# A change to a kernel

A Trainium2 kernel in Tile for eight cores. Each change is traced through the code before it is run; then its result is given, and at the end why.

## The inputs

From the reference program:

~~~python
kernel_name = 'mk_seq_preln_d1_jaxref_r4_a5176c'
~~~

The reference program's inputs, by name, type and shape, before any split over the cores:

~~~text
L0_attn_x: bfloat16 [8, 512, 256]
L0_attn_qw: bfloat16 [256, 256]
L0_attn_qb: bfloat16 [256]
L0_attn_kw: bfloat16 [256, 256]
L0_attn_vw: bfloat16 [256, 256]
L0_attn_vb: bfloat16 [256]
L0_attn_ow: bfloat16 [256, 256]
L0_attn_ob: bfloat16 [256]
L0_attn_lna_w: bfloat16 [256]
L0_attn_lnb_w: bfloat16 [256]
L0_attn_lnc_w: bfloat16 [16]
L0_attn_lnd_w: bfloat16 [16]
L0_attn_lqw: bfloat16 [16, 16]
L0_attn_lqb: bfloat16 [16]
L0_attn_lkw: bfloat16 [16, 16]
L0_attn_lkb: bfloat16 [16]
L0_attn_lvw: bfloat16 [16, 16]
L0_attn_lvb: bfloat16 [16]
L0_ffn_router_weight: bfloat16 [32, 256]
L0_ffn_router_bias: bfloat16 [32]
L0_ffn_gate_w: bfloat16 [32, 128, 256]
L0_ffn_up_w: bfloat16 [32, 128, 256]
L0_ffn_down_w: bfloat16 [32, 256, 128]
L0_ffn_shared_gate_w: bfloat16 [256, 256]
L0_ffn_shared_up_w: bfloat16 [256, 256]
L0_ffn_shared_down_w: bfloat16 [256, 256]
~~~

## The kernel

This version passes the check below.

~~~python
from concourse import mybir
import concourse.bass as bass
BF = mybir.dt.bfloat16
F32 = mybir.dt.float32
ALU = mybir.AluOpType
ACTF = mybir.ActivationFunctionType
AX = mybir.AxisListType
EPS = 1e-5
def input_shard_spec():
    c8 = ("core_a", "core_b", "hbm")
    return {n: (c8, None, None) for n in ("L0_attn_x", "L0_ffn_gate_w", "L0_ffn_up_w", "L0_ffn_down_w")}
def kernel(tc, ins, outs):
    nc = tc.nc
    V, S, G, T, SP = nc.vector, nc.scalar, nc.gpsimd, nc.tensor, nc.sync
    I = {k.replace("L0_", ""): v for k, v in ins.items()}
    out = outs[0]
    x = I["attn_x"][0]
    groups = [list(range(8))]
    from contextlib import ExitStack
    with ExitStack() as es:
        cp = es.enter_context(tc.tile_pool(name="const", bufs=1))
        wk = es.enter_context(tc.tile_pool(name="work", bufs=1))
        fp = es.enter_context(tc.tile_pool(name="ffn", bufs=5))
        ps = es.enter_context(tc.tile_pool(name="psum", bufs=3, space=bass.MemoryType.PSUM))
        ps3 = es.enter_context(tc.tile_pool(name="psum3", bufs=2, space=bass.MemoryType.PSUM))
        ps1 = es.enter_context(tc.tile_pool(name="psum1", bufs=1, space=bass.MemoryType.PSUM))
        cnt = [0]
        def ct(shape, dt=F32, pool=cp):
            cnt[0] += 1
            return pool.tile(shape, dt, name=f"t{cnt[0]}", tag=f"t{cnt[0]}")
        def psg():
            return ps3.tile([128, 512], F32, name="psg", tag="g")
        def psw():
            return ps1.tile([128, 512], F32, name="psw", tag="w")
        turn = [0]
        def psgb():
            turn[0] += 1
            if turn[0] % 3 == 0:
                return ps1.tile([128, 1024], BF, name="pswb", tag="w")
            return ps3.tile([128, 1024], BF, name="psgb", tag="g")
        def psm():
            return ps.tile([128, 512], F32, name="psm", tag="m")
        def psmb():
            return ps.tile([128, 1024], BF, name="psmb", tag="m")
        I32 = mybir.dt.int32
        ET = mybir.EngineType
        obr = ct([128, 256], BF)
        SP.dma_start(out=obr[:], in_=I["attn_ob"][:].partition_broadcast(128))
        xs = ct([128, 4, 256], BF)
        SP.dma_start(out=xs[:], in_=x.rearrange("(j p) h -> p j h", p=128))
        gn, un, dn = ct([128, 4, 256], BF), ct([128, 4, 256], BF), ct([128, 4, 256], BF)
        SP.dma_start(out=gn[:], in_=I["ffn_gate_w"].rearrange("e i h -> i e h"))
        SP.dma_start(out=un[:], in_=I["ffn_up_w"].rearrange("e i h -> i e h"))
        SP.dma_start(out=dn[:].rearrange("p e (a i) -> p e a i", a=2), in_=I["ffn_down_w"].rearrange("e (p a) i -> p e a i", a=2))
        xa = ct([16, 256], BF)
        S.dma_start(out=xa[:], in_=x[0:16, :])
        rwn = ct([32, 256], BF)
        S.dma_start(out=rwn[:], in_=I["ffn_router_weight"][:, :])
        rbr = ct([128, 32], BF)
        S.dma_start(out=rbr[:], in_=I["ffn_router_bias"][:].partition_broadcast(128))
        nat = {}
        def lnat(n, eng):
            t = ct([128, 2, 256], BF)
            eng.dma_start(out=t[:], in_=I[n].rearrange("(k p) c -> p k c", p=128))
            nat[n] = t
        for n in ("attn_qw", "attn_kw", "attn_vw", "attn_ow", "ffn_shared_gate_w", "ffn_shared_up_w", "ffn_shared_down_w"):
            lnat(n, SP)
        ident = ct([128, 128], BF)
        G.memset(ident[:], 0.0)
        G.affine_select(out=ident[:], in_=ident[:], compare_op=ALU.not_equal, fill=1.0, base=0,
                        pattern=[[-1, 128]], channel_multiplier=1)
        l3 = ct([16, 53], BF)
        for i, n in enumerate(("lqw", "lkw", "lvw")):
            G.dma_start(out=l3[:, i * 16:(i + 1) * 16], in_=I["attn_" + n][:, :])
        for i, n in enumerate(("lqb", "lkb", "lvb", "lnc_w", "lnd_w")):
            G.dma_start(out=l3[:, 48 + i:49 + i], in_=I["attn_" + n][:].unsqueeze(1))
        vr = ct([4, 256], BF)
        for i, n in enumerate(("attn_lna_w", "attn_lnb_w", "attn_qb", "attn_vb")):
            G.dma_start(out=vr[i:i + 1, :], in_=I[n][:].unsqueeze(0))
        mask4 = ct([64, 4], BF)
        G.memset(mask4[:], 1.0)
        G.affine_select(out=mask4[:], in_=mask4[:], compare_op=ALU.is_ge, fill=0.0, base=0,
                        pattern=[[-16, 4]], channel_multiplier=1)
        G.affine_select(out=mask4[:], in_=mask4[:], compare_op=ALU.is_ge, fill=0.0, base=15,
                        pattern=[[16, 4]], channel_multiplier=-1)
        bones = ct([64, 4], BF)
        V.tensor_scalar(bones[:], mask4[:], 1.0 / 16, None, op0=ALU.mult)
        ones = ct([128, 128], BF)
        V.memset(ones[:], 1.0)
        mhalf = ct([128, 4], F32)
        V.memset(mhalf[:], -0.5)
        cmat = ct([64, 4, 16], BF)
        V.scalar_tensor_tensor(
            cmat[:], mask4[:].unsqueeze(2).to_broadcast([64, 4, 16]), -1.0 / 16,
            ident[0:64, 0:64].rearrange("p (h d) -> p h d", h=4), op0=ALU.mult, op1=ALU.add)
        rep = ct([16, 4, 16], BF)
        V.tensor_copy(rep[:], ident[0:16, 0:16].unsqueeze(1).to_broadcast([16, 4, 16]))
        dsel = ct([64, 16], F32)
        V.tensor_reduce(dsel[:], ident[0:64, 0:64].rearrange("p (h d) -> p d h", h=4), axis=AX.X, op=ALU.max)
        id2 = ct([16, 2, 16], BF)
        V.tensor_copy(id2[:], ident[0:16, 0:16].unsqueeze(1).to_broadcast([16, 2, 16]))
        ones16 = ct([16, 128], F32)
        V.memset(ones16[:], 1.0)
        tri = ct([128, 4, 4], F32)
        V.memset(tri[:], 0.0)
        for g_ in range(1, 4):
            V.memset(tri[:, g_, 0:g_], 1.0)
        qT = ct([64, 4, 32], F32)
        V.memset(qT[:], 0.0)
        qTb = ct([64, 4, 32], BF)
        V.memset(qTb[:], 0.0)
        kTb = ct([64, 4, 32], BF)
        V.memset(kTb[:], 0.0)
        msk4 = mask4[:].unsqueeze(2).to_broadcast([64, 4, 16])
        cm = cmat[:].rearrange("p h d -> p (h d)")
        id64 = ident[0:64, 0:64]
        def rsq(dst, src):
            n = src.shape[-1]
            G.tensor_tensor(dst, src, mhalf[0:src.shape[0], 0:n], op=ALU.pow)
        iof = ct([32, 32], F32)
        G.iota(iof[:], pattern=[[1, 32]], base=0, channel_multiplier=0, allow_small_or_imprecise_dtypes=True)
        ones_f = ct([32, 1], F32)
        V.memset(ones_f[:], 1.0)
        same = ct([32, 8, 2, 2], BF)
        G.affine_select(out=same[:].rearrange("p c g b -> p (c g b)"), in_=ones[0:32, 0:32], compare_op=ALU.is_gt, fill=0.0, base=0,
                        pattern=[[1, 32]], channel_multiplier=-1)
        gsel = ct([32, 2], BF)
        idr = ident[0:32, 0:32].rearrange("p (c g b) -> p g c b", c=8, g=2)
        with nc.allow_low_precision(reason="0/1 sums"):
            for g_ in range(2):
                V.tensor_reduce(gsel[:, g_:g_ + 1], idr[:, g_], axis=AX.XY, op=ALU.max)
        g16 = ct([32, 1], F32)
        V.tensor_scalar(g16[:], gsel[:, 1:2], 16.0, None, op0=ALU.mult)
        for g_ in range(2):
            V.tensor_scalar(same[:, :, g_, :], same[:, :, g_, :], gsel[:, g_:g_ + 1], None, op0=ALU.mult)
        cidx = ct([32, 1], BF)
        ioe = ct([32, 16], F32)
        G.iota(ioe[:], pattern=[[1, 16]], base=0, channel_multiplier=0, allow_small_or_imprecise_dtypes=True)
        ide = ct([32, 8, 2], F32)
        V.tensor_tensor(ide[:], idr[:, 0], idr[:, 1], op=ALU.add)
        V.tensor_tensor(ide[:].rearrange("p c b -> p (c b)"), ide[:].rearrange("p c b -> p (c b)"), ioe[:], op=ALU.mult)
        with nc.allow_low_precision(reason="integers below 16"):
            V.tensor_reduce(cidx[:], ide[:].rearrange("p c b -> p (c b)"), axis=AX.X, op=ALU.add)
        wall = [ct([128, 8, 1536], BF) for _ in range(2)]
        dall = ct([16, 8], F32)
        every = [ct([128, 8, 512], BF) for _ in range(2)]
        cc = es.enter_context(tc.collective(replica_groups=groups, shared_outs=[w_[:] for w_ in wall] + [dall[:]] + [e_[:] for e_ in every], sems=5))
        def gather(i, dst, src, pat="R p f -> S p R f"):
            inc = cc.remote_dma_broadcast_einops(dst[:], src[:], remote_sem=cc.sems[i], repeat=pat)
            cc.wait_inc(cc.sems[i], inc, acquire=[dst[:]])
        def own_stream():
            for q in range(2):
                mine = ct([128, 2, 768], BF)
                for b in range(2):
                    p_ = psgb()
                    for m, src in enumerate((gn, un, dn)):
                        for k in range(2):
                            T.transpose(p_[:, m * 256 + k * 128:m * 256 + (k + 1) * 128], src[:, 2 * q + b, k * 128:(k + 1) * 128], ident[:])
                    S.copy(mine[:, b, 0:512], p_[:, 0:512])
                    (S.copy if (q, b) != (0, 1) else V.tensor_copy)(mine[:, b, 512:768].rearrange("p (q a) -> p a q", a=2), p_[:, 512:768].rearrange("p (a q) -> p a q", a=2))
                    yield 0.75
                gather(q, wall[q], mine[:].rearrange("p b f -> p (b f)"))
        def route(lg, P, J, res):
            t_ = lambda shape, dt=F32: ct(shape, dt)
            th = t_([P, J, 32])
            S.activation(th[:], lg, ACTF.Tanh, scale=0.5)
            yield 0.45
            sf = t_([P, J, 4, 8])
            V.scalar_tensor_tensor(sf[:].rearrange("p j g e -> p j (g e)"), th[:], 0.5, rb5[0:P].unsqueeze(1).to_broadcast([P, J, 32]),
                                   op0=ALU.mult, op1=ALU.add)
            s = t_([P, J, 32])
            G.tensor_scalar(s[:], th[:], 0.5, 0.5, op0=ALU.mult, op1=ALU.add)
            yield 0.3
            m8 = t_([P, J, 4, 8])
            for j in range(J):
                for g_ in range(4):
                    V.max(m8[:, j, g_, :], sf[:, j, g_, :])
            yield 0.1 + 0.31 * J
            gs = t_([P, J, 4])
            V.tensor_tensor(gs[:], m8[:, :, :, 0], m8[:, :, :, 1], op=ALU.add)
            yield 0.25
            sh = [P, J, 4, 4]
            a_g = gs[:].unsqueeze(3).to_broadcast(sh)
            b_g = gs[:].unsqueeze(2).to_broadcast(sh)
            gt, eq = t_(sh), t_(sh)
            V.tensor_tensor(eq[:], b_g, a_g, op=ALU.is_equal)
            V.tensor_tensor(gt[:], b_g, a_g, op=ALU.is_gt)
            V.tensor_tensor(eq[:], eq[:], tri[0:P].unsqueeze(1).to_broadcast(sh), op=ALU.mult)
            yield 0.6
            V.tensor_tensor(gt[:], gt[:], eq[:], op=ALU.add)
            yield 0.25
            rk_ = t_([P, J, 4])
            V.tensor_reduce(rk_[:], gt[:], axis=AX.X, op=ALU.add)
            yield 0.25
            tm = t_([P, J, 36])
            V.memset(tm[:, :, 32:36], -1e30)
            V.scalar_tensor_tensor(tm[:, :, 0:32].rearrange("p j (g e) -> p j g e", g=4), rk_[:].unsqueeze(3).to_broadcast([P, J, 4, 8]), 1.5, sf[:],
                                   op0=ALU.is_lt, op1=ALU.mult)
            yield 0.25
            v8 = t_([P, J, 8])
            for j in range(J):
                V.max(v8[:, j, :], tm[:, j, 0:32])
            yield 0.15 + 0.1 * J
            V.memset(v8[:, :, 4:8], -1e30)
            yield 0.15
            tr = t_([P, J, 36])
            for j in range(J):
                V.match_replace(tr[:, j, :], v8[:, j, :], tm[:, j, :], 1e30)
            yield 0.15 + 0.1 * J
            ws = t_([P, J])
            if J == 1:
                V.scalar_tensor_tensor(s[:], tr[:, :, 0:32], 1e29, s[:], op0=ALU.is_ge, op1=ALU.mult, accum_out=ws[:])
            else:
                V.scalar_tensor_tensor(s[:], tr[:, :, 0:32], 1e29, s[:], op0=ALU.is_ge, op1=ALU.mult)
                yield 0.3
                V.tensor_reduce(ws[:], s[:], axis=AX.X, op=ALU.add)
            yield 0.3
            V.tensor_scalar(ws[:], ws[:], 1e-20, None, op0=ALU.add)
            yield 0.2
            V.reciprocal(ws[:], ws[:])
            yield 0.2
            w = t_([P, J, 32], BF)
            V.scalar_tensor_tensor(w[:], s[:], 2.5, ws[:].unsqueeze(2).to_broadcast([P, J, 32]), op0=ALU.mult, op1=ALU.mult)
            res["w"] = w
            yield 0.25
        rwT = ct([128, 2, 32], BF)
        xT = ct([128, 2, 512], BF)
        xn = ct([128, 4, 256], BF)
        xnT = [ct([128, 2, 256], BF) for _ in range(2)]
        obc = ct([128, 2], BF)
        cols = ct([128, 2, 4], BF)
        cols4 = ct([64, 4, 4], BF)
        lna, lnb = cols[:, :, 0], cols[:, :, 1]
        qb4, vb4 = cols4[:, :, 2], cols4[:, :, 3]
        act, actf, OH = ct([32, 1], BF), ct([32, 1], F32), ct([32, 32], BF)
        row = ct([1, 40], I32)
        rowN = ct([1, 64], I32)
        wTa = ct([32, 16], BF)
        wdr = nc.dram_tensor("wdr_slots", [32, 512], BF, kind="Internal")
        wb = [ct([128, 8, 256], BF) for _ in range(4)]
        wsl = ct([32, 512], BF)
        acc = [ps1.tile([128, 2, 256], F32, name=f"acc{b}", tag=f"acc{b}") for b in range(2)]
        obr2 = ct([1, 2, 256], BF)
        rb5 = ct([128, 32], F32)
        nat_t = {n: ct([128, 2, 256], BF) for n in nat}
        owT = ct([64, 4, 256], BF)
        def tr_nat(n, q):
            p_ = psgb()
            for ko in range(2):
                for k in range(2):
                    T.transpose(p_[:, k * 256 + ko * 128:k * 256 + (ko + 1) * 128], nat[n][:, ko, k * 128:(k + 1) * 128], ident[:])
            q(nat_t[n][:].rearrange("p k o -> p (k o)"), p_[:, 0:512])
        def main_stream():
            for b in (1, 0):
                av = acc[b][:].rearrange("p j h -> p (j h)")
                T.matmul(av, lhsT=ident[:], rhs=xs[:, 2 * b:2 * b + 2, :].rearrange("p j h -> p (j h)"), start=True, stop=False, skip_group_check=True)
                T.matmul(av, lhsT=ones[0:1, :], rhs=obr[0:1, :].unsqueeze(1).to_broadcast([1, 2, 256]), start=False, stop=False, skip_group_check=True)
            for k in range(2):
                xp = psgb()
                for j in range(4):
                    T.transpose(xp[:, j * 128:(j + 1) * 128], xs[:, j, k * 128:(k + 1) * 128], ident[:])
                S.copy(xT[:, k, :], xp[:, 0:512])
            rwp = psmb()
            for k in range(2):
                T.transpose(rwp[:, k * 32:(k + 1) * 32], rwn[:, k * 128:(k + 1) * 128], ident[0:32, 0:32])
            for k in range(2):
                T.transpose(rwp[:, 128 + k * 128:256 + k * 128], obr[:, k * 128:(k + 1) * 128], ident[:])
            mv4 = ct([128, 4, 2])
            sts = [ct([128, 6]) for _ in range(4)]
            for j in (2, 3, 0, 1):
                V.bn_stats(sts[j][:], acc[j // 2][:, j % 2, :])
            for j in (2, 3, 0, 1):
                V.bn_aggr(mv4[:, j, :], sts[j][:])
            yield 1.2
            V.tensor_copy(rwT[:].rearrange("p k e -> p (k e)"), rwp[:, 0:64])
            V.tensor_copy(obc[:], rwp[:, 128:384].rearrange("p (k o) -> p k o", k=2)[:, :, 0])
            v4 = ct([128, 4])
            V.tensor_scalar(v4[:], mv4[:, :, 1], EPS, None, op0=ALU.add)
            r4 = ct([128, 4])
            rsq(r4[:], v4[:])
            V.tensor_scalar(rb5[:], rbr[:], 0.5, None, op0=ALU.add)
            yield 0.6
            lgp = psm()
            for j in range(4):
                for k in range(2):
                    T.matmul(lgp[:, j * 32:(j + 1) * 32], lhsT=xT[:, k, j * 128:(j + 1) * 128], rhs=rwT[:, k, :], start=(k == 0), stop=False)
                for k in range(2):
                    T.matmul(lgp[:, j * 32:(j + 1) * 32], lhsT=obc[:, k:k + 1].to_broadcast([128, 128]), rhs=rwT[:, k, :], start=False, stop=(k == 1))
            for k in range(2):
                T.matmul(lgp[:, 128:160], lhsT=ones[:], rhs=rwT[:, k, :], start=(k == 0), stop=(k == 1))
            yield 0.8
            lg = ct([128, 4, 32])
            b432 = [128, 4, 32]
            V.tensor_tensor(lg[:], mv4[:, :, 0:1].to_broadcast(b432), lgp[:, 128:160].unsqueeze(1).to_broadcast(b432), op=ALU.mult)
            yield 0.3
            V.tensor_tensor(lg[:], lgp[:, 0:128].rearrange("p (j e) -> p j e", j=4), lg[:], op=ALU.subtract)
            yield 0.3
            V.tensor_tensor(lg[:], lg[:], r4[:].unsqueeze(2).to_broadcast(b432), op=ALU.mult)
            yield 0.3
            res = {}
            nmr = ct([128, 4])
            V.scalar_tensor_tensor(nmr[:], mv4[:, :, 0], -1.0, r4[:], op0=ALU.mult, op1=ALU.mult)
            def norm_stream():
                for b in (1, 0):
                    for j in (2 * b, 2 * b + 1):
                        S.activation(xn[:, j, :], acc[b][:, j % 2, :], ACTF.Identity, scale=r4[:, j:j + 1], bias=nmr[:, j:j + 1])
                    yield 1.2
                    xp = psgb()
                    for k in range(2):
                        for j in range(2):
                            T.transpose(xp[:, k * 256 + j * 128:k * 256 + (j + 1) * 128], xn[:, 2 * b + j, k * 128:(k + 1) * 128], ident[:])
                    yield 0.5
                    S.copy(xnT[b][:].rearrange("p k t -> p (k t)"), xp[:, 0:512])
                    yield 0.5
            spawn(0.8, norm_stream())
            yield from route(lg[:], 128, 4, res)
            w4 = res["w"]
            p_ = psmb()
            for j in range(4):
                T.transpose(p_[0:32, j * 128:(j + 1) * 128], w4[:, j, :], ident[:])
            wTm = ct([32, 512], BF)
            S.copy(wTm[:], p_[0:32, 0:512])
            yield 0.5
            actm = ct([32, 1], F32)
            V.tensor_reduce(actm[:], p_[0:32, 16:512], axis=AX.X, op=ALU.max)
            yield 0.7
            V.tensor_scalar(act[:], actm[:], 0.0, None, op0=ALU.is_gt)
            V.tensor_scalar(actf[:], actm[:], 0.0, None, op0=ALU.is_gt)
            yield 0.3
            lp_ = psm()
            T.matmul(lp_[0:32, 0:1], lhsT=same[:].rearrange("p c g b -> p (c g b)"), rhs=act[:], start=True, stop=True)
            yield 0.2
            rkc = ct([32, 1], F32)
            V.tensor_tensor(rkc[:], lp_[0:32, 0:1], g16[:], op=ALU.add)
            yield 0.2
            V.tensor_scalar(OH[:], iof[:], rkc[:, 0:1], actf[:, 0:1], op0=ALU.is_equal, op1=ALU.mult)
            yield 0.35
            wsp = psm()
            T.matmul(wsp[0:32, :], lhsT=OH[:], rhs=wTm[:], start=True, stop=True)
            lq_ = psm()
            T.matmul(lq_[0:1, 0:32], lhsT=cidx[:], rhs=OH[:], start=True, stop=True)
            T.matmul(lq_[0:1, 32:34], lhsT=act[:], rhs=gsel[:], start=True, stop=True)
            yield 0.4
            S.copy(wsl[:], wsp[0:32, :])
            V.tensor_scalar(row[:, 0:32], lq_[0:1, 0:32], 768.0, None, op0=ALU.mult)
            V.tensor_copy(row[:, 32:34], lq_[0:1, 32:34])
            SP.dma_start(out=wdr[:, :], in_=wsl[:])
            for c in (0, 2, 1, 3):
                SP.dma_start(out=wb[c][:], in_=wdr[c * 8:(c + 1) * 8, 0:256].partition_broadcast(128))
            yield 0.5
        def diff_stream(o_it):
            df = ct([64, 4, 16], F32)
            V.tensor_tensor(df[:], o_it[1][:], o_it[0][:], op=ALU.subtract)
            yield 0.27
            da = ct([64, 1], F32)
            V.tensor_reduce(da[:], df[:].rearrange("p j t -> p (j t)"), axis=AX.X, op=ALU.add, apply_absolute_value=True)
            yield 0.3
            dp = psm()
            T.matmul(dp[0:16, 0:1], lhsT=dsel[:], rhs=da[:], start=True, stop=True)
            yield 0.4
            dm = ct([16, 1], F32)
            V.tensor_copy(dm[:], dp[0:16, 0:1])
            yield 0.2
            gather(2, dall, dm, "R p f -> S p (R f)")
        brk = ct([128, 1], F32)
        def break_stream():
            dtp = psm()
            T.matmul(dtp[:, 0:8], lhsT=ones16[:], rhs=dall[:], start=True, stop=True)
            yield 0.4
            tot = ct([128, 1], F32)
            V.tensor_reduce(tot[:], dtp[:, 0:8], axis=AX.X, op=ALU.add)
            yield 0.2
            V.tensor_scalar(tot[:], tot[:], 1.0 / (8 * 16 * 512 * 16), None, op0=ALU.mult)
            yield 0.2
            rhsv = ct([128, 1], F32)
            V.tensor_scalar(rhsv[:], tot[:], 0.1, 0.01, op0=ALU.mult, op1=ALU.add)
            yield 0.2
            V.tensor_tensor(brk[:], tot[:], rhsv[:], op=ALU.is_lt)
            yield 0.2
        def attn_stream():
            colp = psmb()
            for k in range(2):
                T.transpose(colp[:, k * 4:k * 4 + 4], vr[:, k * 128:(k + 1) * 128], ident[0:4, 0:4])
            for j in range(4):
                T.transpose(colp[0:64, 8 + j * 4:12 + j * 4], vr[:, j * 64:(j + 1) * 64], ident[0:4, 0:4])
            yield 0.3
            V.tensor_copy(cols[:].rearrange("p k c -> p (k c)"), colp[:, 0:8])
            V.tensor_copy(cols4[:].rearrange("p k c -> p (k c)"), colp[0:64, 8:24])
            rp = psm()
            T.matmul(rp[0:64, 0:53], lhsT=rep[:].rearrange("p h d -> p (h d)"), rhs=l3[:], start=True, stop=True)
            st = ct([16, 6])
            V.bn_stats(st[:], xa[:])
            yield 0.5
            mv = ct([16, 2])
            V.bn_aggr(mv[:], st[:])
            lrep = ct([64, 53], F32)
            V.tensor_copy(lrep[:], rp[0:64, 0:53])
            yield 0.25
            va = ct([16, 1])
            V.tensor_scalar(va[:], mv[:, 1:2], 1.0 + EPS, EPS * EPS, op0=ALU.mult, op1=ALU.add)
            ra = ct([16, 1])
            rsq(ra[:], va[:])
            lcols = ct([64, 5], BF)
            V.tensor_copy(lcols[:], lrep[:, 48:53])
            bdn = []
            for i in range(3):
                t = ct([64, 4, 16], BF)
                V.tensor_tensor(t[:], lrep[:, i * 16:(i + 1) * 16].unsqueeze(1).to_broadcast([64, 4, 16]), msk4, op=ALU.mult)
                bdn.append(t)
            lcd = ct([64, 1], F32)
            V.scalar_tensor_tensor(lcd[:], lrep[:, 51:52], 0.25, lrep[:, 52:53], op0=ALU.mult, op1=ALU.mult)
            yield 1.2
            y2 = ct([16, 256], BF)
            V.tensor_scalar(y2[:], xa[:], mv[:, 0:1], ra[:, 0:1], op0=ALU.subtract, op1=ALU.mult)
            lcdm = ct([64, 64], BF)
            V.tensor_scalar(lcdm[:], id64, lcd[:, 0:1], None, op0=ALU.mult)
            bp = psm()
            bflat = [t[:].rearrange("p h d -> p (h d)") for t in bdn]
            T.matmul(bp[0:64, 0:64], lhsT=bflat[0], rhs=cm, start=True, stop=True)
            T.matmul(bp[0:64, 64:128], lhsT=bflat[1], rhs=cm, start=True, stop=True)
            T.matmul(bp[0:64, 128:192], lhsT=bflat[2], rhs=id64, start=True, stop=True)
            T.matmul(bp[0:64, 192:193], lhsT=cm, rhs=lcols[:, 0:1], start=True, stop=True)
            yield 0.3
            bd = ct([64, 192], BF)
            V.tensor_copy(bd[:], bp[0:64, 0:192])
            lqbc = ct([64, 1], F32)
            V.tensor_copy(lqbc[:], bp[0:64, 192:193])
            BDq, BDk, BDv = bd[:, 0:64], bd[:, 64:128], bd[:, 128:192]
            yp = psmb()
            for k in range(2):
                T.transpose(yp[:, k * 16:(k + 1) * 16], y2[:, k * 128:(k + 1) * 128], ident[0:16, 0:16])
            lwp = psm()
            T.matmul(lwp[:, 0:64], lhsT=ones[0:64, :], rhs=lcdm[:], start=True, stop=True)
            yield 0.3
            ypv = yp[:, 0:32].rearrange("p (k t) -> p k t", k=2)
            qaT = ct([128, 2, 16], BF)
            V.tensor_tensor(qaT[:], ypv, lna.unsqueeze(2).to_broadcast([128, 2, 16]), op=ALU.mult)
            kbT = ct([128, 2, 16], BF)
            V.tensor_tensor(kbT[:], ypv, lnb.unsqueeze(2).to_broadcast([128, 2, 16]), op=ALU.mult)
            lwr = ct([128, 64], F32)
            V.tensor_copy(lwr[:], lwp[:, 0:64])
            yield 0.4
            qkv = psm()
            for i, (n, src) in enumerate((("kw", kbT), ("qw", qaT), ("vw", kbT))):
                for j in range(4):
                    for k in range(2):
                        T.matmul(qkv[0:64, i * 64 + j * 16:i * 64 + (j + 1) * 16], lhsT=nat_t["attn_" + n][:, k, j * 64:(j + 1) * 64],
                                 rhs=src[:, k, :], start=(k == 0), stop=(k == 1))
            yield 1.4
            pv = lambda i: qkv[0:64, i * 64:(i + 1) * 64].rearrange("p (j t) -> p j t", j=4)
            V.tensor_copy(kTb[:, :, 0:16], pv(0))
            V.tensor_tensor(qTb[:, :, 0:16], pv(1), qb4.unsqueeze(2).to_broadcast([64, 4, 16]), op=ALU.add)
            V.tensor_tensor(qT[:, :, 0:16], pv(1), qb4.unsqueeze(2).to_broadcast([64, 4, 16]), op=ALU.add)
            vrep = ct([64, 4, 4, 16], BF)
            V.tensor_tensor(vrep[:], pv(2).unsqueeze(2).to_broadcast([64, 4, 4, 16]),
                            vb4.unsqueeze(2).unsqueeze(3).to_broadcast([64, 4, 4, 16]), op=ALU.add)
            tkp = psm()
            T.matmul(tkp[:, 0:64], lhsT=lcols[:, 1:2].to_broadcast([64, 128]), rhs=cm, start=True, stop=False, skip_group_check=True)
            for j in range(4):
                T.matmul(tkp[32 * j:32 * (j + 1), 0:64], lhsT=kTb[:, j, :], rhs=BDk, start=False, stop=True, skip_group_check=True)
            sqk = ct([128, 64])
            S.activation(sqk[:], tkp[:, 0:64], ACTF.Square)
            yield 1.0
            vk = ct([128, 4])
            V.tensor_reduce(vk[:], sqk[:].rearrange("p (h d) -> p h d", h=4), axis=AX.X, op=ALU.add)
            yield 0.25
            V.tensor_scalar(vk[:], vk[:], 1.0 / 16, EPS, op0=ALU.mult, op1=ALU.add)
            rk = ct([128, 4])
            rsq(rk[:], vk[:])
            vip = psg()
            T.matmul(vip[0:64, 0:256], lhsT=lcols[:, 2:3].to_broadcast([64, 64]),
                     rhs=id64.unsqueeze(1).to_broadcast([64, 4, 64]), start=True, stop=False, skip_group_check=True)
            for j in range(4):
                T.matmul(vip[0:64, j * 64:(j + 1) * 64], lhsT=vrep[:, j].rearrange("p r t -> p (r t)"), rhs=BDv, start=False, stop=True,
                         skip_group_check=True)
            mskb = mask4[:].unsqueeze(1).unsqueeze(3).to_broadcast([64, 4, 4, 16])
            BDvi = ct([64, 4, 4, 16], BF)
            V.tensor_tensor(BDvi[:], vip[0:64, 0:256].rearrange("p (j h d) -> p j h d", j=4, h=4), mskb, op=ALU.mult)
            yield 1.5
            kn1 = ct([128, 4, 16])
            V.tensor_tensor(kn1[:], tkp[:, 0:64].rearrange("p (h d) -> p h d", h=4), rk[:].unsqueeze(2).to_broadcast([128, 4, 16]), op=ALU.mult)
            yield 0.25
            kn = ct([128, 64], BF)
            V.tensor_tensor(kn[:], kn1[:].rearrange("p h d -> p (h d)"), lwr[:], op=ALU.mult)
            yield 0.25
            knp = psmb()
            T.transpose(knp[0:64, 0:128], kn[:], ident[:])
            yield 0.2
            BDkn = ct([64, 4, 4, 16], BF)
            V.tensor_tensor(BDkn[:], knp[0:64, 0:128].rearrange("p (j t) -> p j t", j=4)[:, :, 0:16].unsqueeze(2).to_broadcast([64, 4, 4, 16]),
                            mskb, op=ALU.mult)
            o_it = []
            of2 = ct([64, 4, 2, 16], BF)
            for it in range(3):
                tp = psm()
                T.matmul(tp[0:64, 0:128], lhsT=BDq, rhs=qTb[:].rearrange("p j t -> p (j t)"), start=True, stop=True)
                yield 0.2
                sq = wk.tile([64, 128], BF, name="sq", tag="sq")
                S.activation(sq[:], tp[0:64, 0:128], ACTF.Square, bias=lqbc[:, 0:1])
                tb = wk.tile([64, 128], BF, name="tb", tag="tb")
                V.tensor_scalar(tb[:], tp[0:64, 0:128], lqbc[:, 0:1], None, op0=ALU.add)
                yield 0.4
                lp = psm()
                for j in range(4):
                    T.matmul(lp[32 * j:32 * (j + 1), 64:68], lhsT=sq[:, 32 * j:32 * (j + 1)], rhs=bones[:], start=True, stop=True)
                for j in range(4):
                    T.matmul(lp[32 * j:32 * (j + 1), 0:64], lhsT=tb[:, 32 * j:32 * (j + 1)],
                             rhs=BDkn[:, j].rearrange("p h k -> p (h k)"), start=True, stop=True)
                yield 0.6
                vq = wk.tile([128, 4], F32, name="vq", tag="vq")
                V.tensor_scalar(vq[:], lp[:, 64:68], EPS, None, op0=ALU.add)
                rq = wk.tile([128, 4], F32, name="rq", tag="rq")
                rsq(rq[:], vq[:])
                lv = lp[:, 0:64].rearrange("p (h k) -> p h k", h=4)
                mx = wk.tile([128, 4], F32, name="mx", tag="mx")
                V.tensor_reduce(mx[:], lv, axis=AX.X, op=ALU.max)
                yield 0.25
                dd = wk.tile([128, 4, 16], F32, name="dd", tag="dd")
                V.tensor_tensor(dd[:], lv, mx[:].unsqueeze(2).to_broadcast([128, 4, 16]), op=ALU.subtract)
                yield 0.75
                V.tensor_tensor(dd[:], dd[:], rq[:].unsqueeze(2).to_broadcast([128, 4, 16]), op=ALU.mult)
                th = wk.tile([128, 64], F32, name="th", tag="th")
                S.activation(th[:], dd[:].rearrange("p h k -> p (h k)"), ACTF.Tanh, scale=0.5)
                yield 0.75
                bb = wk.tile([128, 64], F32, name="bb", tag="bb")
                V.tensor_scalar(bb[:], th[:], -1.0, 1.0, op0=ALU.mult, op1=ALU.add)
                yield 0.25
                V.reciprocal(bb[:], bb[:])
                yield 0.6
                ee = wk.tile([128, 4, 16], F32, name="ee", tag="ee")
                V.scalar_tensor_tensor(ee[:].rearrange("p h k -> p (h k)"), th[:], 1.0, bb[:], op0=ALU.add, op1=ALU.mult)
                yield 0.27
                sm = wk.tile([128, 4], F32, name="sm", tag="sm")
                V.tensor_reduce(sm[:], ee[:], axis=AX.X, op=ALU.add)
                yield 0.25
                V.reciprocal(sm[:], sm[:])
                yield 0.22
                at = wk.tile([128, 4, 16], BF, name="at", tag="at")
                V.tensor_tensor(at[:], ee[:], sm[:].unsqueeze(2).to_broadcast([128, 4, 16]), op=ALU.mult)
                yield 0.25
                ap_ = psmb()
                T.transpose(ap_[0:64, 0:128], at[:].rearrange("p h k -> p (h k)"), ident[:])
                yield 0.2
                aT = wk.tile([64, 128], BF, name="aT", tag="aT")
                V.tensor_copy(aT[:], ap_[0:64, 0:128])
                yield 0.25
                op_ = psm()
                for j in range(4):
                    T.matmul(op_[0:64, 32 * j:32 * (j + 1)], lhsT=BDvi[:, j].rearrange("p h d -> p (h d)"),
                             rhs=aT[:, 32 * j:32 * (j + 1)], start=True, stop=True)
                yield 0.3
                ov = op_[0:64, 0:128].rearrange("p (j t) -> p j t", j=4)
                if it < 2:
                    V.tensor_tensor(qTb[:], qT[:], ov, op=ALU.add)
                if it > 0:
                    V.tensor_copy(of2[:, :, it - 1, :], ov[:, :, 0:16])
                if it == 0:
                    V.tensor_tensor(qT[:], qT[:], ov, op=ALU.add)
                if it < 2:
                    o = ct([64, 4, 16], F32)
                    V.tensor_copy(o[:], ov[:, :, 0:16])
                    o_it.append(o)
                yield 0.3
                if it == 1:
                    spawn(0.0, diff_stream(o_it))
            x1p = psm()
            for j in range(4):
                T.matmul(x1p[0:32, 0:256], lhsT=of2[:, j].rearrange("p v t -> p (v t)"), rhs=owT[:, j, :], start=(j == 0), stop=False)
            T.matmul(x1p[0:32, 0:256], lhsT=ones[0:1, 0:32], rhs=obr[0:1, :], start=False, stop=False)
            T.matmul(x1p[0:32, 0:256], lhsT=id2[:].rearrange("p v t -> p (v t)"), rhs=xa[:], start=False, stop=True)
            yield 0.8
            sta = ct([32, 6])
            V.bn_stats(sta[:], x1p[0:32, 0:256])
            yield 0.45
            mva = ct([32, 2])
            V.bn_aggr(mva[:], sta[:])
            yield 0.2
            vva = ct([32, 1])
            V.tensor_scalar(vva[:], mva[:, 1:2], EPS, None, op0=ALU.add)
            rra = ct([32, 1])
            rsq(rra[:], vva[:])
            yield 0.9
            xna = ct([32, 256])
            V.tensor_scalar(xna[:], x1p[0:32, 0:256], mva[:, 0:1], rra[:, 0:1], op0=ALU.subtract, op1=ALU.mult)
            yield 0.5
            hl = ct([32, 2, 256], BF)
            V.tensor_copy(hl[:, 0, :], xna[:])
            yield 0.25
            V.tensor_tensor(hl[:, 1, :], xna[:], hl[:, 0, :], op=ALU.subtract)
            yield 0.45
            hp = psmb()
            for i in range(2):
                for k in range(2):
                    T.transpose(hp[:, (i * 2 + k) * 32:(i * 2 + k + 1) * 32], hl[:, i, k * 128:(k + 1) * 128], ident[0:32, 0:32])
            yield 0.4
            hT = ct([128, 2, 2, 32], BF)
            V.tensor_copy(hT[:].rearrange("p i k t -> p (i k t)"), hp[:, 0:128])
            yield 0.3
            lap = psm()
            for i in range(2):
                for k in range(2):
                    T.matmul(lap[0:32, 0:32], lhsT=hT[:, i, k, :], rhs=rwT[:, k, :], start=(i + k == 0), stop=(i + k == 2))
            yield 0.3
            res = {}
            yield from route(lap[0:32, 0:32].unsqueeze(1), 32, 1, res)
            wap = psmb()
            T.transpose(wap[0:32, 0:32], res["w"][:, 0, :], ident[0:32, 0:32])
            yield 0.3
            yield from break_stream()
            h0, h1 = hT[:, 0, :, 0:16], hT[:, 0, :, 16:32]
            hd = ct([128, 2, 16], F32)
            V.tensor_tensor(hd[:], h0, h1, op=ALU.subtract)
            od = ct([64, 4, 16], F32)
            V.tensor_tensor(od[:], of2[:, :, 0], of2[:, :, 1], op=ALU.subtract)
            wlo = ct([32, 16], F32)
            V.tensor_copy(wlo[:], wap[0:32, 16:32])
            wd = ct([32, 16], F32)
            V.tensor_tensor(wd[:], wap[0:32, 0:16], wlo[:], op=ALU.subtract)
            yield 0.6
            V.scalar_tensor_tensor(wTa[:], wd[:], brk[0:32, 0:1], wlo[:], op0=ALU.mult, op1=ALU.add)
            V.scalar_tensor_tensor(xnT[0][:, :, 0:16], hd[:], brk[:, 0:1], h1, op0=ALU.mult, op1=ALU.add)
            of = ct([64, 4, 16], BF)
            V.scalar_tensor_tensor(of[:], od[:], brk[0:64, 0:1], of2[:, :, 1], op0=ALU.mult, op1=ALU.add)
            wsa = psm()
            T.matmul(wsa[0:32, 0:16], lhsT=OH[:], rhs=wTa[:], start=True, stop=True)
            yield 0.4
            wTs = ct([32, 32, 16], BF)
            V.tensor_tensor(wTs[:], wsa[0:32, 0:16].unsqueeze(1).to_broadcast([32, 32, 16]),
                            ident[0:32, 0:32].unsqueeze(2).to_broadcast([32, 32, 16]), op=ALU.mult)
            for j in range(4):
                T.matmul(acc[0][0:16, 0, :], lhsT=of[:, j, :], rhs=owT[:, j, :], start=False, stop=False, skip_group_check=True)
            yield 0.6
            wbp = psm()
            T.matmul(wbp[:], lhsT=ones[0:32, :], rhs=wTs[:].rearrange("p e t -> p (e t)"), start=True, stop=True)
            yield 0.4
            for c in range(4):
                V.tensor_copy(wb[c][:, :, 0:16], wbp[:, c * 128:(c + 1) * 128].rearrange("p (e t) -> p e t", e=8))
            flX = ct([32, 1], F32)
            V.tensor_reduce(flX[:], wTa[:], axis=AX.X, op=ALU.max)
            yield 0.9
            flN = ct([32, 1], BF)
            V.tensor_scalar(flN[:], flX[:], 0.0, actf[:, 0:1], op0=ALU.is_gt, op1=ALU.is_gt)
            yield 0.2
            anyp = psm()
            T.matmul(anyp[0:1, 0:1], lhsT=flN[:], rhs=ones[0:32, 0:1], start=True, stop=True)
            T.matmul(anyp[0:1, 32:64], lhsT=flN[:], rhs=ident[0:32, 0:32], start=True, stop=True)
            yield 0.2
            V.tensor_copy(rowN[:, 0:1], anyp[0:1, 0:1])
            V.tensor_copy(rowN[:, 32:64], anyp[0:1, 32:64])
        def qkv_stream():
            for n in ("kw", "qw", "vw"):
                tr_nat("attn_" + n, S.copy)
                yield 0.55
        def prep_stream():
            for n in ("gate", "up", "down"):
                tr_nat(f"ffn_shared_{n}_w", S.copy)
                yield 0.8
            owp = psgb()
            for j in range(4):
                for k in range(2):
                    T.transpose(owp[0:64, j * 256 + k * 128:j * 256 + (k + 1) * 128], nat["attn_ow"][:, k, j * 64:(j + 1) * 64], ident[:])
            S.copy(owT[:].rearrange("p j o -> p (j o)"), owp[0:64, :])
            yield 1.0
        sgT, suT, sdT = (nat_t[f"ffn_shared_{n}_w"] for n in ("gate", "up", "down"))
        wf = [w_[:].rearrange("p c f -> p (c f)") for w_ in wall]
        why = "a sum of one-hot selected indices below 16, times 768"
        def regs(r0, n, engines=(ET.PE,), hi=15 * 768):
            _, vals = nc.values_load_multi_w_load_instructions(row[0:1, r0:r0 + n], engines=engines, min_val=0, max_val=hi,
                                                               skip_runtime_bounds_check_because=why)
            return list(vals)
        U = 8
        ENG = (ET.PE, ET.Activation, ET.DVE)
        def gu(gl, ul, b, wbe, n=256, st=None):
            g = psg()
            for k in range(2):
                T.matmul(g[:, 0:n], lhsT=gl(k), rhs=xnT[b][:, k, 0:n], start=(k == 0), stop=(k == 1))
            for k in range(2):
                T.matmul(g[:, 256:256 + n], lhsT=ul(k), rhs=xnT[b][:, k, 0:n], start=(k == 0), stop=(k == 1))
            sg_ = st[0] if st else fp.tile([128, 256], BF, name="sg", tag="sg")
            S.activation(sg_[:, 0:n], g[:, 0:n], ACTF.Silu)
            h1 = st[1] if st else fp.tile([128, 256], BF, name="h1", tag="h1")
            V.tensor_tensor(h1[:, 0:n], sg_[:, 0:n], g[:, 256:256 + n], op=ALU.mult)
            if wbe is None:
                return h1
            if callable(wbe):
                wbe = wbe()
            h2 = st[2] if st else fp.tile([128, 256], BF, name="h2", tag="h2")
            V.tensor_tensor(h2[:, 0:n], h1[:, 0:n], wbe, op=ALU.mult)
            return h2
        def down(h, dl, b):
            for j in range(2):
                T.matmul(acc[b][:, j, :], lhsT=h[:, j * 128:(j + 1) * 128], rhs=dl, start=False, stop=False, skip_group_check=True)
        def wbc(s):
            w_ = psw()
            T.matmul(w_[:, 0:256], lhsT=ident[0:32, s:s + 1].to_broadcast([32, 128]), rhs=wsl[:, 256:512], start=True, stop=True)
            o_ = fp.tile([128, 256], BF, name="wbs", tag="wbs")
            S.copy(o_[:], w_[:, 0:256])
            return o_[:]
        LAG = 2
        pend = []
        def flush(n):
            while len(pend) > n:
                down(*pend.pop(0))
        def shared(b):
            sh = lambda t, m: (lambda k: t[:, k, m * 128:(m + 1) * 128])
            for m in range(2):
                pend.append((gu(sh(sgT, m), sh(suT, m), b, None), sdT[:, m, :], b))
                yield 0.5
                flush(LAG)
                yield 0.25
        def slot(q, s, r, b, st=None):
            at_ = lambda o, n: wf[q][:, bass.ds(r + o, n)]
            h = gu(lambda k: at_(k * 128, 128), lambda k: at_(256 + k * 128, 128), b, wb[2 * q + s // 8][:, s % 8, :] if b == 0 else (lambda: wbc(16 * q + s)), st=st)
            return h, at_(512, 256), b
        def group(q, b):
            for s in range(U):
                if s % 4 == 0:
                    rr = regs(16 * q + s, 4)
                pend.append(slot(q, s, rr[s % 4], b))
                yield 0.66 if b else 0.52
                flush(LAG)
                yield 0.27
        def rest(q, b, s=U):
            (n_,) = nq[q]
            with tc.If(n_ > s):
                rr = regs(16 * q + s, 2)
                for d in [slot(q, s + i, rr[i], b, fix[i]) for i in range(2)]:
                    down(*d)
                if s + 2 < 16:
                    rest(q, b, s + 2)
        def finish_half(b):
            ob_ = ct([128, 512], BF)
            S.copy(ob_[:], acc[b][:].rearrange("p j h -> p (j h)"))
            gather(3 + b, every[b], ob_)
            ov = out.rearrange("r (j p) h -> p r j h", p=128)
            for j in range(2):
                SP.dma_start(out=ov[:, :, 2 * b + j, :], in_=every[b][:, :, j * 256:(j + 1) * 256])
        fix = [[ct([128, 256], BF) for _ in range(3)] for _ in range(2)]
        nq = []
        def ffn_b():
            yield from shared(1)
            yield max(0.0, 18.0 - clock[0])
            nq.extend(regs(32 + q, 1, ENG, 16) for q in range(2))
            for q in range(2):
                yield from group(q, 1)
                rest(q, 1)
                yield 1.6
            flush(0)
            yield 0.5
            finish_half(1)
        def ffn_a():
            (fany,) = nc.values_load_multi_w_load_instructions(rowN[0:1, 0:1], engines=ENG, min_val=0, max_val=32, skip_runtime_bounds_check_because=why)[1]
            with tc.If(fany != 0):
                for e in range(32):
                    (fe,) = nc.values_load_multi_w_load_instructions(rowN[0:1, 32 + e:33 + e], engines=ENG, min_val=0, max_val=1, skip_runtime_bounds_check_because=why)[1]
                    with tc.If(fe != 0):
                        q, o = (e % 4) // 2, (2 * (e // 4) + e % 2) * 768
                        wbx = psm()
                        T.matmul(wbx[:, 0:16], lhsT=ident[0:32, e:e + 1].to_broadcast([32, 128]), rhs=wTa[:], start=True, stop=True)
                        h = gu(lambda k: wf[q][:, o + k * 128:o + (k + 1) * 128], lambda k: wf[q][:, o + 256 + k * 128:o + 256 + (k + 1) * 128], 0, wbx[:, 0:16], 16, fix[0])
                        T.matmul(acc[0][0:16, 0, :], lhsT=h[:, 0:16], rhs=wf[q][:, o + 512:o + 768], start=False, stop=False, skip_group_check=True)
            rest(0, 0)
            rest(1, 0)
            yield from group(0, 0)
            yield from group(1, 0)
            yield from shared(0)
            flush(0)
            finish_half(0)
        clock = [0.0]
        live = []
        def spawn(dt_, g_):
            live.append([clock[0] + dt_, len(live) + 50, g_])
        def merge(*streams):
            live.extend([t, i, g_] for i, (t, g_) in enumerate(streams))
            while live:
                live.sort(key=lambda v: (v[0], v[1]))
                clock[0] = live[0][0]
                cur = live[0]
                dt_ = next(cur[2], None)
                if dt_ is None:
                    live.remove(cur)
                else:
                    cur[0] += dt_
        if True:
            merge((3.0, main_stream()), (4.8, own_stream()), (7.0, qkv_stream()), (6.8, attn_stream()), (9.0, prep_stream()), (12.5, ffn_b()))
            for _ in ffn_a():
                pass
~~~

## The check

Each version is built for the chip and then run in the instruction-level simulator with its race detector on. The run must end, and the outputs must be finite and agree with the reference within bounds. A version can fail by a data race, a semaphore race, a deadlock, NaN or inf, wrong values, a read of memory that it has not written, or a refusal by the build. The simulator fills memory that was never written with NaN and refuses most reads of bytes that still belong to an earlier tile. Tile gives a tile its slot at its first write; tiles of one tag take their slots in the order in which the code first writes them, while other ready work may be reordered; a deadlock over slots is found when the kernel is built. The race detector takes semaphore waits and drains, with what follows from them, as order. Queue order serves between TensorE's matmuls and transposes, except in the row-tile case below; on another engine it does not order a compute instruction's write after an earlier compute instruction's read, whatever the distance. It also counts as data races, when nothing orders them, two engines on one PSUM bank and 32-partition quadrant, reads included; two matmuls from different row tiles of one tiling mode into one bank and quadrant; and two Pool instructions in which different Q7 cores both read or both write the same 16 partitions, the cores being counted from each operand's start partition. A wait on an engine's compute instruction covers its earlier compute instructions. Most reads of SBUF or PSUM bytes last written under another tensor's name are refused, padding included.

## Change 1, to the kernel above

~~~diff
--- before.py
+++ after.py
@@ -782,6 +782,7 @@
                 else:
                     cur[0] += dt_
         if True:
-            merge((3.0, main_stream()), (4.8, own_stream()), (7.0, qkv_stream()), (6.8, attn_stream()), (9.0, prep_stream()), (12.5, ffn_b()))
+            for g_ in ((3.0, own_stream()), (3.0, main_stream()), (7.0, qkv_stream()), (6.8, attn_stream()), (9.0, prep_stream()), (12.5, ffn_b())):
+                merge(g_)
             for _ in ffn_a():
                 pass
~~~

### Trace

1. The diff has one hunk. The single `merge(...)` over six streams becomes a loop that calls `merge(g_)` once per `(time, stream)` pair, in the order own, main, qkv, attn, prep, ffn_b; own's start time changes from 4.8 to 3.0. No instruction or shape is altered. What changes is the order in which the code writes instructions, and so the first-write order in PSUM tags "m", "g", "w" and each const tile's order of write and read.

2. Does the call still work in Python? `merge(*streams)` receives one tuple, so `streams` is `((t, g_),)`, and `live.extend` unpacks it. `while live` runs until the stream and anything it spawned are finished. `clock[0]` may step back between calls, as when qkv begins at 7.0, but it serves only for sorting and for `yield max(0.0, 18.0 - clock[0])`, which stays non-negative. The calls are valid.

3. own_stream alone reads `gn`, `un`, `dn` and `ident`, all written before any stream. It takes four `psgb()` tiles: turns 1 and 2 from "g", turn 3 from "w", turn 4 from "g". Each is copied out before the next is taken, so nothing stays held. `gather(0)` and `gather(1)` then write `wall`, which is read only in ffn_b and ffn_a.

4. main_stream reads `xs`, `obr`, `rwn`, `rbr` and constants. `rb5` is written by `V.tensor_scalar(rb5[:], rbr[:], 0.5, ...)` before `route` reads it. `spawn(0.8, norm_stream())` joins the same `live` list, so `xnT` is written before this call returns. `act`, `OH`, `row`, `wsl` and `wb` are all written here. Its "m" tiles have short lives against three slots.

5. qkv_stream follows and writes `nat_t` for kw, qw and vw. attn_stream reads those at `lhsT=nat_t["attn_" + n]`, now later in code order than the copies, so those three are covered.

6. attn_stream runs next, to its end, before prep_stream has issued anything. Cross-stream names it reads: `rwT`, `rb5`, `OH`, `actf`, `xnT[0]`, `wb` and `acc[0]` all come from main, done. `dall` is read in `break_stream`; at it = 1 attn executes `spawn(0.0, diff_stream(o_it))`, which needs 0.27 + 0.3 + 0.4 + 0.2 = 1.17 before its gather. The third iteration alone yields more than 5, so the gather is written before break_stream.

7. One name remains: `owT`. Who writes it before attn's use? The allocation is `owT = ct([64, 4, 256], BF)`, with no memset. Its only writer is in prep_stream: `S.copy(owT[:].rearrange("p j o -> p (j o)"), owp[0:64, :])`. Attn reads it after the three iterations: `T.matmul(x1p[0:32, 0:256], lhsT=of2[:, j]..., rhs=owT[:, j, :], ...)` for j = 0 to 3, and again in `T.matmul(acc[0][0:16, 0, :], lhsT=of[:, j, :], rhs=owT[:, j, :], ...)`.

8. Times from the former interleaving: prep began at 9.0 and, after three yields of 0.8, wrote `owT` at about 11.4. Attn began at 6.8 and had yielded about 6.5 by `BDvi`, so it was near 13 before its iterations even began. The write therefore came first in code order. Now attn is exhausted before prep's first `next`, so all eight reads of `owT` precede its only write. Tile draws dependencies from code order: the later S.copy becomes a write after those reads and cannot be moved ahead to feed them. The matmuls have no producer for `rhs`.

9. Can earlier bytes stand in? `owT` has its own tag in a pool with bufs=1, so no earlier tile of that tag supplies them. The tile gets its slot at its first write, which lies after the reads. The bytes are unwritten, filled with NaN at best, and the read itself is what the check refuses.

10. Remaining places: prep writes the shared `nat_t` tiles before ffn_b reads `sgT`, `suT` and `sdT`. ffn_b reads `row`, `wb`, `wsl` and `xnT[1]`, written by main. `rowN` comes from attn before ffn_a. No further inversion appears.

11. The inversion on `owT` is certain on every schedule and is met at the first `x1p` matmul. NaN further on, or a builder objection to a tile without a slot, would be only another face of it. The forecast is a read of memory never written.

Verdict before the run: it reads memory that it has not written, or goes out of bounds (chance of passing: 3 in 100).

### Result

The version read memory that it had not written, or went out of bounds.

~~~text
concourse.bass_interp.WorkerFailure: Worker process crashed during simulation: 2 (exit code 1), 5 (exit code 1), 6 (exit code 1), 7 (exit code 1), 8 (exit code 1)
Worker 2 raised RuntimeError: Attempt to read data for sbuf tensor t73_250 (id: 76) accessed memory that's uninitialized
(The other workers' errors are in this exception's `raised`, and on stderr.)
~~~

## Trying a fix

Step 7 found this fault. The 73rd `ct` call in code order allocates `owT`, so `t73` is its tag; the message blames an SBUF read on worker 2. The single writer of `owT` is in `prep_stream`, so that stream must be merged before `attn_stream`.

~~~diff
--- before.py
+++ after.py
@@ -783,5 +783,5 @@
                     cur[0] += dt_
         if True:
-            for g_ in ((3.0, own_stream()), (3.0, main_stream()), (7.0, qkv_stream()), (6.8, attn_stream()), (9.0, prep_stream()), (12.5, ffn_b())):
+            for g_ in ((3.0, own_stream()), (3.0, main_stream()), (7.0, qkv_stream()), (9.0, prep_stream()), (6.8, attn_stream()), (12.5, ffn_b())):
                 merge(g_)
             for _ in ffn_a():
~~~

The write of `owT` now precedes all eight reads in code order, and the streams still run one after another. `prep_stream` reads only `nat` and `ident`, both written before any stream, and its four `psgb()` tiles are copied out in turn. The PSUM pools keep their eight banks. What remains is a second fault hidden behind the crash, perhaps from serial order around the If blocks of `ffn_b`; none shows in the code. Chance of passing: 88 in 100.

The patched version passed the check.

The run confirms step 7: with `prep_stream` merged before `attn_stream` the version passes, though it was not run on a chip. The patch cures the fault, since the copy into `owT` now feeds its readers. It keeps the serial loop and gives up only the order of attn ahead of prep. Moving the `owp` block alone into an earlier stream would also place the write first; no run tested that.

## Why change 1 failed

Tile takes dependencies from code order, so a copy written after its readers can only follow them as a write after read. That rule, with the single writer and the refused read, decides the case. Before the change only the merged clock protected these lines: prep reached its copy at 11.4, while attn was still before its iterations.

A chip would be harmed (not run): by the code, the output projection multiplies bytes that hold no `attn_ow` weights, and the result enters `acc[0]`.

The trace in hindsight. Step 7 decided it, by asking who writes `owT`; step 8 completed it with the order of the two streams.

One number in step 8 is off. "Attn ... had yielded about 6.5 by `BDvi`" should be 5.9: 0.3 + 0.5 + 0.25 + 1.2 + 0.3 + 0.3 + 0.4 + 1.4 + 1.0 + 0.25, which puts that write at 12.7. The iterations begin after another 1.5 + 0.25 + 0.25 + 0.2, at 14.9. Both still lie after 11.4, so the conclusion holds.

Step 6's sum of 1.17 and its third iteration above 5 (5.84) recount correctly.

The result settles step 11's doubt about a builder objection: the build went through and the simulated read was refused. Step 10's finding of no further inversion agrees with the patched version, which only swaps two streams. Step 10 is wrong, though, that ffn_b reads `wb`: `slot` takes `wb` only `if b == 0`, and ffn_b runs with b = 1 and uses `wbc`, which reads `wsl`. Likewise step 6 lists `xnT[0]` and `wb` among the names attn reads, while attn only writes columns 0 to 15 of them. Neither slip touches the verdict.

To carry over. When interleaved generator streams are made to run one after another, list every tile that one stream writes and another reads, and check that each writer's stream now comes before its readers. Where two streams write the same bytes, as main and attn do in columns 0 to 15 of `wb`, check the order of the writes too. Start times in the scheduler may have been the only thing that put the write first.
